# A change to a kernel

A Trainium2 kernel in raw Bass. Each change is traced through the code before it is run; then its result is given, and at the end why.

## The inputs

From the reference program:

~~~python
kernel_name = 'mk_gps_d4_gnn_r16_1f8160'
~~~

The reference program's inputs, by name, type and shape:

~~~text
x: float32 [3125, 256]
src: int32 [50000]
dst: int32 [50000]
edge_weight: float32 [50000]
L0_gnn_W: float32 [256, 256]
L0_gnn_att_src: float32 [4, 64]
L0_gnn_att_dst: float32 [4, 64]
L0_gnn_bias: float32 [256]
L0_gnn_gamma: float32 [256]
L0_gnn_beta: float32 [256]
L0_mix_w_qkv: float32 [256, 768]
L0_mix_b_qkv: float32 [768]
L0_mix_kln_g: float32 [32]
L0_mix_kln_b: float32 [32]
L0_mix_vln_g: float32 [32]
L0_mix_vln_b: float32 [32]
L0_mix_w1: float32 [256, 256]
L0_mix_b1: float32 [256]
L0_mix_w2: float32 [256, 256]
L0_mix_b2: float32 [256]
L0_ffn_gate_w: float32 [256, 8]
L0_ffn_gate_b: float32 [8]
L0_ffn_W1: float32 [8, 256, 512]
L0_ffn_b1: float32 [8, 512]
L0_ffn_W2: float32 [8, 512, 256]
L0_ffn_b2: float32 [8, 256]
L1_gnn_c1_w1: float32 [256, 256]
L1_gnn_c1_b1: float32 [256]
L1_gnn_c1_w2: float32 [256, 256]
L1_gnn_c1_b2: float32 [256]
L1_gnn_c1_g: float32 [256]
L1_gnn_c1_b: float32 [256]
L1_gnn_bn1_g: float32 [256]
L1_gnn_bn1_b: float32 [256]
L1_gnn_c2_w1: float32 [256, 256]
L1_gnn_c2_b1: float32 [256]
L1_gnn_c2_w2: float32 [256, 256]
L1_gnn_c2_b2: float32 [256]
L1_gnn_c2_g: float32 [256]
L1_gnn_c2_b: float32 [256]
L1_gnn_bn2_g: float32 [256]
L1_gnn_bn2_b: float32 [256]
L1_mix_W_qkv: float32 [256, 384]
L1_mix_W_out: float32 [128, 256]
L1_mix_b_out: float32 [256]
L1_ffn_Wg: float32 [256, 8]
L1_ffn_bg: float32 [8]
L1_ffn_bias: float32 [8]
L1_ffn_W1: float32 [8, 256, 512]
L1_ffn_b1: float32 [8, 512]
L1_ffn_W2: float32 [8, 512, 256]
L1_ffn_b2: float32 [8, 256]
L2_gnn_W: float32 [256, 256]
L2_gnn_att_src: float32 [8, 32]
L2_gnn_att_dst: float32 [8, 32]
L2_gnn_bias: float32 [256]
L2_gnn_gamma: float32 [256]
L2_gnn_beta: float32 [256]
L2_mix_W_qkv: float32 [256, 768]
L2_mix_b_qkv: float32 [768]
L2_mix_W_out: float32 [256, 256]
L2_mix_b_out: float32 [256]
L2_ffn_attention_mask: float32 [8, 1, 1, 256]
L2_ffn_wr: float32 [256, 1]
L2_ffn_br: float32 [1]
L2_ffn_w1: float32 [256, 1024]
L2_ffn_b1: float32 [1024]
L2_ffn_w2: float32 [1024, 256]
L2_ffn_b2: float32 [256]
L3_gnn_W1: float32 [256, 512]
L3_gnn_b1: float32 [512]
L3_gnn_W2: float32 [512, 512]
L3_gnn_b2: float32 [512]
L3_gnn_W3: float32 [512, 256]
L3_gnn_b3: float32 [256]
L3_mix_wq: float32 [256, 256]
L3_mix_wk: float32 [256, 256]
L3_mix_wv: float32 [256, 256]
L3_mix_wo: float32 [256, 256]
L3_mix_bo: float32 [256]
L3_mix_ln_k_g: float32 [64]
L3_mix_ln_k_b: float32 [64]
L3_mix_ln_v_g: float32 [64]
L3_mix_ln_v_b: float32 [64]
L3_ffn_Wr: float32 [256, 8]
L3_ffn_br: float32 [8]
L3_ffn_ln_g: float32 [8, 256]
L3_ffn_ln_b: float32 [8, 256]
L3_ffn_W1: float32 [8, 256, 1024]
L3_ffn_b1: float32 [8, 1024]
L3_ffn_W2: float32 [8, 1024, 256]
L3_ffn_b2: float32 [8, 256]
~~~

## The kernel

This version passes the check below. Parts that the changes do not touch are left out, as marked.

~~~python
import numpy as np
import concourse.bass as bass
from concourse import mybir
from contextlib import ExitStack
F32 = mybir.dt.float32
BF16 = mybir.dt.bfloat16
U16 = mybir.dt.uint16
I32 = mybir.dt.int32
ALU = mybir.AluOpType
ACT = mybir.ActivationFunctionType
AX = mybir.AxisListType.X
N, D, E = 3125, 256, 50000
P, T = 125, 25
# ... lines 14 to 26 left out
    def put(self, name, *key, by=1):
        v = self.value[name] = self.value.get(name, 0) + by
        assert v < 32000, name
        if key:
            self.steps[key] = (name, v)
        return self.sem(name), by
    def land(self, name, *key):
        return self.put(name, *key, by=16)
    def of(self, *key):
        name, v = self.steps.get(key, ("none", 1))
        return self.sem(name), v
    def last(self, name):
        return self.sem(name), self.value[name]
# ... lines 40 to 50 left out
        before, self.held[i], self.where[key] = self.held[i], key, i
        return self.aps[i], before
    def of(self, *key):
        return self.aps[self.where.get(key, 0)]
# ... lines 55 to 62 left out
def bcast(v, n, k=1):
    s = list(v.shape)
    return v.unsqueeze(k).broadcast_to(s[:k] + [n] + s[k:])
# ... lines 66 to 68 left out
def program(nc, inp, out):
    ctx = ExitStack()
    book = Book(lambda name: ctx.enter_context(nc.semaphore(name)))
    put, land, of, last = book.put, book.land, book.of, book.last
    arena = ctx.enter_context(nc.sbuf_tensor("arena", [128, WORDS], F32))
    banks = Banks([ctx.enter_context(nc.psum_tensor(f"bank{i}", [128, 512], F32)) for i in range(8)])
    def at(off, *dims, p=P, dt=F32):
        n = int(np.prod(dims))
        words = n if dt in (F32, I32) else (n + 1) // 2
        assert off + words <= WORDS, (off, words)
        v = arena[0:p, off:off + words]
        if dt != F32:
            v = v.bitcast(dt)
            v = v[:, 0:n]
        if len(dims) == 2:
            v = v.rearrange("p (a b) -> p a b", a=dims[0])
        elif len(dims) == 3:
            v = v.rearrange("p (a b c) -> p a b c", a=dims[0], b=dims[1])
        return v
    def dd(name, shape, dt=F32):
        return nc.dram_tensor(name, shape, dt, kind="Internal").ap()
    def vec_n(name):
        src = inp[name] if len(inp[name].shape) == 1 else inp[name].rearrange("a b -> (a b)")
        return src.partition_broadcast(P)
# ... lines 93 to 96 left out
    def rest(e, k):
        e.drain().then_inc(book.sem("rest"), 1)
        e.wait_ge(book.sem("rest"), 5 * k)
        return k
# ... lines 101 to 170 left out
    def norm_tiles_dve(e, g, src, dst, by=None, between=None):
        for i, (t0, t1) in enumerate(HALVES):
# ... lines 173 to 190 left out
            for t in range(t0, t1):
                if t % 2 == 0:
                    e.tensor_scalar(dst[:, t, :], src[:, t, :], mv[:, t, 0:1], rs[:, t:t + 1], ALU.subtract,
                                    ALU.mult).then_inc(*put("norm_v", g, "tile", t))
    def norm_tiles_act(e, g, src, dst, between=None):
        for i, (t0, t1) in enumerate(HALVES):
# ... lines 197 to 201 left out
            for t in range(t0, t1):
                if t % 2:
                    e.activation(dst[:, t, :], src[:, t, :], ACT.Identity, bias=rs2[:, t:t + 1],
                                 scale=rs[:, t:t + 1]).then_inc(*put("norm_s", g, "tile", t))
# ... lines 206 to 263 left out
    def lin_n_pe(e, g, srcT, k, W, f, tiles, f0=0, bias=None, sem="lin_p", lo=0, hi=8):
        for t in tiles:
# ... lines 266 to 268 left out
            odd = bias is not None and t % 2
# ... lines 270 to 272 left out
            if odd:
                ins = e.matmul(ps[0:P, 0:f], ones[0:1, 0:P], bias, start=False, stop=True)
# ... lines 275 to 332 left out
        for ps, before in pair:
# ... lines 334 to 364 left out
    def l0_keys_dve(e):
        g = "m0"
        e.wait_ge(*of(g, "loads"))
        for i in range(2):
            for v in (m0W[i].rearrange("p k (h c) -> p (k h) c", c=32), m0b[i].rearrange("p (h c) -> p h c", c=32)):
# ... lines 370 to 373 left out
                settle(e, e.tensor_tensor(v, v, bcast(s, 32, 2), ALU.subtract), "mix_v", g, "weights", i)
# ... lines 375 to 389 left out
        def scale(u):
# ... lines 391 to 396 left out
        for u in range(len(UNITS) + 2):
# ... lines 398 to 401 left out
            if u > 1:
                scale(u - 2)
# ... lines 404 to 454 left out
    def l0_queries_act(e):
        g = "m0"
        for ci, (n0, w) in enumerate(CH):
            for oo in range(2):
# ... lines 459 to 462 left out
                e.activation(m0qc[ci % 2][:, oo, 0:w], banks.of(g, "q", ci, oo)[:, 0:w], ACT.Identity,
                             bias=m0bq[:, oo:oo + 1]).then_inc(*put("mix_s", g, "q", ci, oo))
            for oo in range(2):
# ... lines 466 to 469 left out
                e.activation(m0hc[ci % 2][:, oo, 0:w], banks.of(g, "h", ci, oo)[:, 0:w], ACT.Gelu,
                             bias=m0b1[:, oo:oo + 1]).then_inc(*put("mix_s", g, "h", ci, oo))
# ... lines 472 to 598 left out
    def l3_weights_dve(e):
        e.wait_ge(*of("m3", "loads"))
        for W in m3W[1:]:
# ... lines 602 to 604 left out
            settle(e, e.tensor_tensor(v, v, bcast(m3mean, 64, 2), ALU.subtract), "mix_v", "m3", "centred")
        e.tensor_tensor(X, X, bcast(m3bo, T), ALU.add).then_inc(*put("mix_v", "m3", "biased"))
    def l3_mix_dve(e):
# ... lines 608 to 616 left out
        def scale(u):
# ... lines 618 to 630 left out
        for u in range(len(UNITS)):
            yield from spread(u)
            yield from scale(u)
# ... lines 634 to 677 left out
        ps, before = banks.take(g, "ctx", **HIGH)
# ... lines 679 to 711 left out
    def l1_mix_act(e):
# ... lines 713 to 718 left out
        for t in range(T):
# ... lines 720 to 722 left out
            if t == 8:
                e.wait_ge(*of(g, "max"))
                e.activation(m1kT, m1kT, ACT.Exp, bias=m1sm[:, 0:1], accum_out=m1sm[:, 1:2]).then_inc(
# ... lines 726 to 790 left out
    def l2_mix_sp(e):
        e.dma_start(m2W, mat(inp["L2_mix_W_qkv"])).then_inc(*land("mix_w"))
        e.dma_start(m2b, inp["L2_mix_b_qkv"][0:512].partition_broadcast(P)).then_inc(*land("mix_w"))
        e.dma_start(m2bv, inp["L2_mix_b_qkv"][512:768].partition_broadcast(128)).then_inc(*land("mix_w"))
# ... lines 795 to 874 left out
    def l2_mix_act(e):
        g = "m2"
        def keys(b):
# ... lines 878 to 890 left out
            for j, t in enumerate(ts):
                yield c + 13 + 2 * j
                e.wait_ge(*of(g, "kcoef", b))
                e.activation(m2k[t % 10], m2k[t % 10], ACT.Square, bias=m2var[:, t:t + 1], scale=m2inv[:, t:t + 1]).then_inc(
# ... lines 895 to 904 left out
        def queries(ci):
# ... lines 906 to 911 left out
            for j in range(n):
                yield c_q(ci) + 24 + j
                e.wait_ge(*of(g, "qcoef", ci))
                e.activation(q[j], q[j], ACT.Square, bias=var[:, j:j + 1], scale=inv[:, j:j + 1]).then_inc(
# ... lines 916 to 923 left out
            for j in range(n):
                yield c_q(ci) + 39 + j
                e.wait_ge(*of(g, "qscale", ci))
                e.activation(q[j], q[j], ACT.Copy, scale=sc[:, j:j + 1]).then_inc(*put("mix_s", g, "qn", n0 // P + j))
# ... lines 928 to 934 left out
            for oo in range(2):
# ... lines 936 to 939 left out
                e.activation(m2vc[ci % 2][:, oo, 0:w], banks.of(g, "at", ci, oo)[:, 0:w], ACT.Identity,
                             bias=m2bvt[:, oo:oo + 1]).then_inc(*put("mix_s", g, "at", ci, oo))
# ... lines 942 to 1050 left out
    class Moe:
        def __init__(self, g, pre, hid, fn, kind, gate_w, biases, affine=False, last=False):
# ... lines 1053 to 1072 left out
            self.cnt, self.tl, self.st, self.CM = (at(o + 8 * i, *v, p=128) for i, v in enumerate(((8,), (8,), (8,), (8, T))))
# ... lines 1074 to 1077 left out
            self.sl, self.shi, self.slo = (at(o + i * 50, 2, T) for i in range(3))
# ... lines 1079 to 1102 left out
    def moe_sp(e, m):
# ... lines 1104 to 1124 left out
        def weights(k):
# ... lines 1126 to 1133 left out
            e.dma_start(m.b2[i], inp[m.pre + "_b2"][bass.ds(v, 1), :].rearrange("o f -> (o f)").partition_broadcast(128)
# ... lines 1135 to 1185 left out
        ps, before = banks.take(g, "rows_")
# ... lines 1187 to 1239 left out
    def moe_act(e, m):
# ... lines 1241 to 1246 left out
        for k in range(NT):
            b1 = m.W[k % 3][:, 2 * m.hid + m.hp * D:2 * m.hid + m.hp * D + m.hp]
            for oo in range(m.hp):
# ... lines 1250 to 1252 left out
                e.activation(m.H[k % 2][:, oo, :], banks.of(g, "h", k, oo)[:, 0:SLOTS], m.fn,
                             bias=b1[:, oo:oo + 1]).then_inc(*put("moe_a", g, "h", k, oo))
# ... lines 1255 to 1268 left out
    def moe_dve(e, m):
# ... lines 1270 to 1272 left out
        ps = banks.of(g, "logits")[0:P, 0:200].rearrange("p (t e) -> p t e", e=8)
# ... lines 1274 to 1276 left out
        if m.kind != "two":
            settle(e, e.tensor_reduce(m.mx, L, AX, ALU.max), "moe_v")
            settle(e, e.tensor_tensor(L, L, bcast(m.mx, 8, 2), ALU.subtract), "moe_v", g, "centred")
# ... lines 1280 to 1284 left out
        else:
            moe_top2(e, m, L)
            settle(e, e.tensor_tensor(L, L, bcast(m.m1, 8, 2), ALU.subtract), "moe_v", g, "centred")
# ... lines 1288 to 1306 left out
        settle(e, e.tensor_reduce(m.tl, m.CM, AX, ALU.add), "moe_v")
        settle(e, e.memset(m.st[:, 0:1], 0.0), "moe_v")
        settle(e, e.tensor_tensor_scan(m.st[:, 1:8], ones[:, 0:7], m.tl[:, 0:7], 0.0, ALU.mult, ALU.add), "moe_v")
# ... lines 1310 to 1315 left out
        for i, pick in enumerate((m.sel, m.o1)):
            settle(e, e.tensor_tensor(m.TM, pick, m.R, ALU.mult), "moe_v")
            settle(e, e.tensor_reduce(m.sl[:, i, :], m.TM, AX, ALU.add), "moe_v")
        settle(e, e.tensor_scalar(m.shi, m.sl, 1.0 / 128, -127.0 / 256, ALU.mult, ALU.add), "moe_v")
        settle(e, e.tensor_scalar(m.shi, m.shi, MAGIC, None, ALU.add), "moe_v")
        settle(e, e.tensor_scalar(m.shi, m.shi, MAGIC, None, ALU.subtract), "moe_v")
        settle(e, e.scalar_tensor_tensor(out=m.slo, in0=m.shi, scalar=-128.0, in1=m.sl, op0=ALU.mult, op1=ALU.add), "moe_v")
# ... lines 1323 to 1331 left out
        ps = banks.of(g, "rows_")
        e.wait_ge(*of(g, "partmm", 1))
        e.tensor_scalar(m.rno, ps[:, 0:64], 1.0, None, ALU.subtract).then_inc(*put("moe_v"))
# ... lines 1335 to 1396 left out
    def l2_ffn_sp(e):
# ... lines 1398 to 1400 left out
        e.dma_start(f2row, row_of(0, 0, N).partition_broadcast(P)).then_inc(*land("row", "f2", "row"))
# ... lines 1402 to 1404 left out
        ps, before = banks.take(g, "wT")
# ... lines 1406 to 1430 left out
    def l2_ffn_act(e):
        g = "f2"
        for ci, (n0, w) in enumerate(CH):
            for oo in range(8):
# ... lines 1435 to 1437 left out
                e.activation(f2H[ci % 2][:, oo, 0:w], banks.of(g, "h", ci, oo)[:, 0:w], ACT.Gelu_apprx_tanh,
                             bias=f2b1[:, oo:oo + 1]).then_inc(*put("half_s", g, "h", ci, oo))
# ... lines 1440 to 1446 left out
        e.memset(f2r, 0.0).then_inc(*put("half_v"))
        e.tensor_tensor(X, X, XN, ALU.add).then_inc(*put("half_v"))
        e.wait_ge(*of(g, "row"))
        n = 0
        for ci, (n0, w) in enumerate(CH):
            t0, t1 = n0 // P, (n0 + w) // P
            for t in range(t0, t1):
                sc, lo, hi = f2wN[:, t:t + 1], t * P, (t + 1) * P
                e.wait_ge(*last("half_v"))
                if t:
                    e.tensor_scalar(f2jk[:, 0:lo], f2row[:, 0:lo], sc, None, ALU.is_ge, ALU.add,
                                    accum_out=f2r[:, 0, t:t + 1]).then_inc(*put("half_v"))
                e.wait_ge(*last("half_v"))
                e.tensor_scalar(f2jk[:, lo:N], f2row[:, lo:N], sc, None, ALU.is_gt, ALU.add,
                                accum_out=f2r[:, 1, t:t + 1]).then_inc(*put("half_v"))
                e.wait_ge(*last("half_v"))
                e.scalar_tensor_tensor(out=f2jk[:, lo:hi], in0=f2row[:, lo:hi], scalar=sc, in1=tri, op0=ALU.is_equal,
                                       op1=ALU.mult, accum_out=f2r[:, 2, t:t + 1]).then_inc(*put("half_v"))
            e.wait_ge(*last("half_v"))
            r0 = f2r[:, 0, t0:t1]
            settle(e, e.tensor_tensor(r0, r0, f2r[:, 1, t0:t1], ALU.add), "half_v")
            settle(e, e.tensor_tensor(r0, r0, f2r[:, 2, t0:t1], ALU.add), "half_v")
            settle(e, e.tensor_scalar(r0, r0, 1560.5, None, ALU.is_lt), "half_v")
            settle(e, e.tensor_tensor(f2cf[:, t0:t1], r0, f2wN[:, t0:t1], ALU.mult), "half_v")
            for t in range(t0, t1):
                y = f2Y[n % 2]
                n += 1
                e.wait_ge(*of(g, "ymm", t))
                settle(e, e.tensor_tensor(y, banks.of(g, "y", t)[0:P, 0:D], f2b2, ALU.add), "half_v", g, "y", t)
                e.scalar_tensor_tensor(out=X[:, t, :], in0=y, scalar=f2cf[:, t:t + 1], in1=X[:, t, :], op0=ALU.mult,
                                       op1=ALU.add).then_inc(*put("half_v", g, "x", "done", t))
    KC = 416
    NB, PB = 400, 40
    ROWS = KC // 4
    eidx, edl, ew = at(Q0, KC, p=128, dt=I32), at(Q0 + 416, KC, p=128), at(Q0 + 832, KC, p=128)
    etid, etidi = at(Q0 + 1248, KC, p=128), at(Q0 + 1664, KC, p=128, dt=I32)
    efirst = at(Q0 + 2080, KC, p=128)
    sRf, sRb = at(Q0 + 2496, 512, p=ROWS), at(Q0 + 3008, 512, p=ROWS)
    sB = [at(Q0 + 3520 + ROWS * i, ROWS, p=8) for i in range(4)]
    ncnt, nempty, ndinv = at(Q0 + 3936, T), at(Q0 + 3961, T), at(Q0 + 3986, T)
    J128 = at(Q0 + 4011, 128, p=128)
    eTK = at(Q0 + 4139, KC, p=T, dt=BF16)
    iotaL, iotaP = at(Q0 + 4347, P, p=128), at(Q0 + 4472, 1, p=128)
    J104 = J128[0:ROWS, 128 - ROWS:128]
    VAL = at(42000, NB, 6, p=128)
    ADR = at(44400, NB, p=128, dt=I32)
    p0 = XN0
    pSI, pDI = at(p0, NB, dt=I32), at(p0 + 400, NB, dt=I32)
    pT, pL, pW = at(p0 + 800, NB), at(p0 + 1200, NB), at(p0 + 1600, NB)
    pSLOT, pC1 = at(p0 + 2500, NB), at(p0 + 2900, NB)
    pSLOT_K = at(p0 + 2500, KC, p=128)
    pCS, pNCH, pTOT, pUP, pBASE = (at(p0 + 3600 + 32 * i, T, p=128) for i in range(5))
    pROW = [at(p0 + 4056 + 250 * i, 4, 125, p=100, dt=BF16) for i in range(3)]
    pCT, pNS = at(p0 + 2500, NB), at(p0 + 2900, NB)
    pONES = at(p0 + 4806, 4, 125, p=100, dt=BF16)
    pHC = [at(p0 + 5060 + 250 * i, 500, dt=BF16) for i in range(2)]
    pIDB = at(p0 + 5560, P, dt=BF16)
    pS0 = at(p0 + 5640, T, PB + 1, dt=BF16)
# ... lines 1505 to 1512 stand in the diff
    pJK = [at(41700 + 63 * i, P, dt=BF16) for i in range(4)]
    pJS = [at(40600 + 25 * i, 2, T, dt=BF16) for i in range(4)]
    SPARE = 128 - P
    REC = dd("REC", [128 * KC + SPARE * NB, 6])
# ... lines 1517 to 1522 stand in the diff
        e.iota(ADR, pattern=[[SPARE, NB]], base=128 * KC - P, channel_multiplier=1).then_inc(*put("prep_g"))
        e.iota(etidi, pattern=[[1, KC]], base=0, channel_multiplier=0).then_inc(*put("prep_g", "p", "iotas"))
        e.memset(J128, 0.0).then_inc(*put("prep_g"))
        e.wait_ge(*last("prep_g"))
# ... lines 1527 to 1535 stand in the diff
                if b == 0:
                    e.wait_ge(*of("p", "padded"))
            if b > 7:
                e.wait_ge(*of("p", "moved", b - 8))
            e.indirect_dma_start(out=REC[:, :], out_offset=bass.IndirectOffsetOnAxis(ap=ADR[:, b:b + 1], axis=0),
                                 in_=VAL[:, b, :], in_offset=None).then_inc(*land("sort%d" % (b % 8), "p", "moved", b))
        for i in range(8):
            e.wait_ge(*of("p", "moved", NB - 1 - i))
    def edges_sp(e):
        e.dma_start(pDI, inp["dst"].rearrange("(p b) -> p b", b=NB)).then_inc(*land("edges", "p", "targets"))
        e.dma_start(pSI, inp["src"].rearrange("(p b) -> p b", b=NB)).then_inc(*land("edges"))
        e.dma_start(pW, inp["edge_weight"].rearrange("(p b) -> p b", b=NB)).then_inc(
            *land("edges", "p", "edges"))
        for a, b in SPANS:
            e.dma_start(X[a:b], rows(inp["x"], P)[a:b]).then_inc(*land("x", "x"))
    def prep_sp(e):
        e.wait_ge(*of("p", "pad"))
        e.dma_start(REC[0:128 * KC, :].rearrange("(p k) c -> p (k c)", p=128), pPAD.rearrange("p k c -> p (k c)")).then_inc(
            *land("prep_pad", "p", "padded"))
        e.wait_ge(*of("p", "one"))
        e.dma_start(LIFT[2].rearrange("(q r) c -> r q c", r=100), pONES).then_inc(*land("prep_rows", "p", "rows"))
        for i, dsts in enumerate(((LROW,), (LIFT[1], LIFT[3]), (LIFT[0], LIFT[4]))):
            e.wait_ge(*of("p", "rowout", i))
# ... lines 1559 to 1565 stand in the diff
                e.wait_ge(*of("p", "onehot", j - 2))
            if r == 0:
                bs = slice(i * PB, (i + 1) * PB)
                if i == 0:
# ... lines 1570 to 1580 stand in the diff
        for i, src in enumerate((pL, pCT, pNS)):
            ps, before = banks.take("p", "rowout", i, lo=0, hi=7)
            if before:
                e.wait_ge(*of(*before))
            if i:
                e.wait_ge(*of("p", "lifts"))
            for q in range(4):
                ins = e.transpose(ps[0:100, q * 125:(q + 1) * 125], src[:, q * 100:(q + 1) * 100], ident[0:P, 0:P])
            ins.then_inc(*put("prep_p", "p", "rowmm", i))
        e.wait_ge(*of("p", "st"))
        all_, before = banks.take("p", "count", lo=7, hi=8)
        if before:
            e.wait_ge(*of(*before))
        def count(c):
            e.wait_ge(*of("p", "small", c))
            e.matmul(all_[0:P, 0:500], pIDB, pHC[c % 2], start=(c == 0), stop=(c == NB // 20 - 1)).then_inc(
                *put("prep_p", "p", "countmm", c))
        for c in range(NB // 20):
            ps, before = banks.take("p", "hist", c, lo=0, hi=7)
            if before:
# ... lines 1601 to 1607 stand in the diff
        count(NB // 20 - 1)
        e.wait_ge(*of("p", "count"))
        for key, lhs in (("tot", ones[0:P, :]), ("up", upper)):
            ps, before = banks.take("p", key, lo=0, hi=7)
            if before:
                e.wait_ge(*of(*before))
            e.matmul(ps[0:lhs.shape[1], 0:T], lhs, ncnt, start=True, stop=True).then_inc(*put("prep_p", "p", key + "mm"))
        for n in range(NB // 2):
            i, r = n // 20, n % 20
            if r == 0:
                e.wait_ge(*of("p", "lifted", i))
                e.wait_ge(*of("p", "lo", i))
            if n > 7:
                e.wait_ge(*of("p", "pairs", n - 8))
            for j in range(2):
                b = 2 * r + j
                ins = e.matmul(banks.aps[n % 8][0:P, 175 * j:175 * j + 175], pZ[i % 2][:, b, :], pX[i % 2][:, b, :],
                               start=True, stop=True)
            ins.then_inc(*put("prep_p", "p", "pairsmm", n))
    def prep_act(e):
        for i in range(3):
            e.wait_ge(*of("p", "rowmm", i))
            e.activation(pROW[i].rearrange("p q c -> p (q c)"), banks.of("p", "rowout", i)[0:100, 0:500], ACT.Copy).then_inc(
# ... lines 1631 to 1636 stand in the diff
            h = banks.of("p", "hist", c)[0:P, 0:500]
            e.activation(pHC[c % 2], h, ACT.Copy).then_inc(*put("prep_s", "p", "small", c))
            e.activation(pHB[c // 2][:, :, 1 + c % 2 * 20:21 + c % 2 * 20], h.rearrange("p (j t) -> p t j", t=T), ACT.Copy).then_inc(
                *put("prep_s", "p", "hist", c))
        e.wait_ge(*of("p", "deg"))
        e.activation(ndinv, ndinv, ACT.Sqrt).then_inc(*put("prep_s", "p", "root"))
        e.wait_ge(*of("p", "blank"))
        for i in range(NB // PB):
            e.wait_ge(*of("p", "scan", i))
            if i > 1:
                e.wait_ge(*of("p", "pairsmm", 20 * i - 21))
            e.activation(pX[i % 2][0:P, :, 0:T], pHB[i][:, :, 0:PB].rearrange("p t b -> p b t"), ACT.Copy
                         ).then_inc(*put("prep_s", "p", "hi", i))
    def prep_dve(e):
        for v in (iotaL, iotaP):
# ... lines 1652 to 1665 stand in the diff
            ins.then_inc(*put("prep_v"))
        e.wait_ge(*last("prep_v"))
        def split(val, t, l, key):
            settle(e, e.tensor_scalar(t, val, 0.008, -0.496, ALU.mult, ALU.add), "prep_v")
            settle(e, e.tensor_scalar(t, t, MAGIC, None, ALU.add), "prep_v")
            settle(e, e.tensor_scalar(t, t, MAGIC, None, ALU.subtract), "prep_v")
            settle(e, e.scalar_tensor_tensor(out=l, in0=t, scalar=-125.0, in1=val, op0=ALU.mult, op1=ALU.add), "prep_v",
                   "p", key)
        split(VAL[0:P, :, 5], pT, pL, "tl")
        settle(e, e.tensor_scalar(pCT, pT, -12.0, None, ALU.add), "prep_v")
        settle(e, e.scalar_tensor_tensor(out=pNS, in0=pCT, scalar=-0.5, in1=pCT, op0=ALU.mult, op1=ALU.mult),
# ... lines 1677 to 1692 stand in the diff
                e.wait_ge(*of("p", "piece", j))
                if i > 1:
                    e.wait_ge(*of("p", "pairsmm", 20 * i - 21))
                bs = slice(20 * r, 20 * r + 20)
                e.tensor_scalar(pX[i % 2][0:P, bs, 2 * T:], pLR[r], iotaP[0:P, :], None, ALU.is_equal).then_inc(*put("prep_v"))
                e.tensor_scalar(pZ[i % 2][0:P, bs, :], pLR[r], iotaP[0:P, :], None, ALU.is_equal).then_inc(
                    *put("prep_v", "p", "onehot", j))
        def scan(i):
            if i < NB // PB:
                v = pHB[i].rearrange("p t b -> p (t b)")
                settle(e, e.tensor_copy(pHB[i][:, :, 0], pHB[i - 1][:, :, PB] if i else pBASE[0:P, :]), "prep_v")
                settle(e, e.tensor_tensor_scan(v, pS0.rearrange("p t b -> p (t b)"), v, 0.0, ALU.mult, ALU.add), "prep_v",
                       "p", "scan", i)
        def low(i):
            if i < NB // PB:
                x = pX[i % 2]
                e.wait_ge(*of("p", "hi", i))
                e.tensor_tensor(x[0:P, :, T:2 * T], pHB[i][:, :, 0:PB].rearrange("p t b -> p b t"),
                                x[0:P, :, 0:T], ALU.subtract).then_inc(*put("prep_v", "p", "lo", i))
        e.wait_ge(*of("p", "hist", NB // 20 - 1))
        e.wait_ge(*of("p", "countmm", NB // 20 - 1))
        settle(e, e.tensor_reduce(ncnt, banks.of("p", "count")[0:P, 0:500].rearrange("p (j t) -> p t j", t=T), AX, ALU.add),
               "prep_v", "p", "count")
        e.tensor_scalar(nempty, ncnt, 0.0, None, ALU.is_equal).then_inc(*put("prep_v"))
        e.tensor_scalar(ndinv, ncnt, 1.0, None, ALU.add).then_inc(*put("prep_v", "p", "deg"))
        e.wait_ge(*of("p", "totmm"))
        settle(e, e.tensor_scalar(pNCH, banks.of("p", "tot")[:, 0:T], 1.0 / 128, 127.0 / 256, ALU.mult, ALU.add), "prep_v",
               "p", "tot")
        settle(e, e.tensor_scalar(pNCH, pNCH, MAGIC, None, ALU.add), "prep_v")
        settle(e, e.tensor_scalar(pNCH, pNCH, MAGIC, None, ALU.subtract), "prep_v")
        settle(e, e.tensor_tensor_scan(pCS, ones[:, 0:T], pNCH, 0.0, ALU.mult, ALU.add), "prep_v")
        e.wait_ge(*of("p", "upmm"))
        settle(e, e.tensor_copy(pUP[0:P, :], banks.of("p", "up")[0:P, 0:T]), "prep_v", "p", "up")
        settle(e, e.tensor_tensor(pTOT, pCS, pNCH, ALU.subtract), "prep_v")
        settle(e, e.scalar_tensor_tensor(out=pBASE[0:P, :], in0=pTOT[0:P, :], scalar=128.0, in1=pUP[0:P, :], op0=ALU.mult,
                                         op1=ALU.add), "prep_v")
        scan(0)
# ... lines 1730 to 1742 stand in the diff
                e.wait_ge(*of("p", "pairs", n - 2))
            for j in range(2):
                b, ps, o = 2 * n + j, banks.aps[n % 8][0:P, :], 175 * j
                e.scalar_tensor_tensor(out=pJK[2 * (n % 2) + j], in0=ps[:, o + 50:o + 175], scalar=1.0, in1=tri,
                                       op0=ALU.is_ge, op1=ALU.mult, accum_out=pRANK[:, b:b + 1])
                ins = e.scalar_tensor_tensor(out=pJS[2 * (n % 2) + j], in0=ps[:, o:o + 50].rearrange("p (s t) -> p s t", t=T),
                                             scalar=1.0, in1=bcast(pST[:, b, :], 2), op0=ALU.mult, op1=ALU.mult,
                                             accum_out=pSLOT[:, b:b + 1])
            ins.then_inc(*put("prep_v", "p", "pairs", n))
            if r % 10 == 9:
                bs = slice(n // 10 * 20, n // 10 * 20 + 20)
                s, c1 = pSLOT[:, bs], pC1[:, bs]
                e.wait_ge(*last("prep_v"))
                settle(e, e.tensor_tensor(s, s, pRANK[:, bs], ALU.add), "prep_v")
                settle(e, e.tensor_scalar(c1, s, 1.0 / 128, -127.0 / 256, ALU.mult, ALU.add), "prep_v")
                settle(e, e.tensor_scalar(c1, c1, MAGIC, None, ALU.add), "prep_v")
                settle(e, e.tensor_scalar(c1, c1, MAGIC, None, ALU.subtract), "prep_v")
                settle(e, e.scalar_tensor_tensor(out=s, in0=c1, scalar=-128.0, in1=s, op0=ALU.mult, op1=ALU.add), "prep_v")
                settle(e, e.scalar_tensor_tensor(out=s, in0=s, scalar=float(KC), in1=c1, op0=ALU.mult, op1=ALU.add), "prep_v")
                settle(e, e.tensor_copy(ADR[0:P, bs], s), "prep_v", "p", "address", n // 10)
        e.wait_ge(*of("p", "root"))
        e.reciprocal(ndinv, ndinv).then_inc(*put("prep_v"))
        settle(e, e.tensor_copy(pSLOT_K, etid), "prep_v")
        settle(e, e.tensor_scalar(etid, pSLOT_K, pCS[:, 0:1], None, ALU.is_ge), "prep_v")
        for t in range(1, T - 1):
            settle(e, e.scalar_tensor_tensor(out=etid, in0=pSLOT_K, scalar=pCS[:, t:t + 1], in1=etid, op0=ALU.is_ge,
                                             op1=ALU.add), "prep_v")
        settle(e, e.tensor_scalar(eTK, etid[0:T, :], iotaP[0:T, :], None, ALU.is_equal), "prep_v", "p", "tiles")
    r0 = XN0
    rREC = at(r0, KC, 6, p=128)
    rDST, rPREV, rNEXT = (at(r0 + 2496 + 512 * i, 512, p=ROWS) for i in range(3))
    rROW = [at(r0 + 4032 + 256 * i, 512, p=ROWS, dt=BF16) for i in range(3)]
    rNEb = at(r0 + 4800, KC, p=128)
    rB = [at(r0 + 5216 + 8 * i, 8, p=ROWS) for i in range(4)]
    rEDGE = at(r0 + 5256, 2, p=1)
    def order_sp(e):
        e.dma_start(rREC.rearrange("p k c -> p (k c)"), REC[0:128 * KC, :].rearrange("(p k) c -> p (k c)", p=128)).then_inc(
            *land("order", "o", "rec"))
        e.wait_ge(*of("o", "edge"))
        e.dma_start(DSTR[:, 0:1], rEDGE[:, 0:1]).then_inc(*land("order_e"))
        e.dma_start(DSTR[:, 512 * ROWS + 1:512 * ROWS + 2], rEDGE[:, 1:2]).then_inc(*land("order_e"))
        e.wait_ge(*of("o", "row", 3))
        e.dma_start(DSTR[:, 1:512 * ROWS + 1].rearrange("o (r j) -> (o r) j", j=512), rDST).then_inc(
            *land("order_e", "o", "dst"))
        e.wait_ge(*of("o", "dst"))
        e.dma_start(rPREV, DSTR[:, 0:512 * ROWS].rearrange("o (r j) -> (o r) j", j=512)).then_inc(*land("order_n"))
        e.dma_start(rNEXT, DSTR[:, 2:512 * ROWS + 2].rearrange("o (r j) -> (o r) j", j=512)).then_inc(
            *land("order_n", "o", "near"))
        for i, dst in enumerate((SLR, STR, DLR)):
            e.wait_ge(*of("o", "row", i))
            e.dma_start(dst, rROW[i]).then_inc(*land("order_r", "o", "rows"))
        e.wait_ge(*of("o", "rows"))
        e.wait_ge(*of("o", "near"))
    def order_pe(e):
        e.wait_ge(*of("o", "rec"))
        v = rREC.rearrange("p (r g) c -> p g r c", g=4)
        for i, c in enumerate((3, 4, 1, 5)):
            ps, before = banks.take("o", "row", i)
# ... lines 1801 to 1804 left out
            ins.then_inc(*put("order_p", "o", "rowmm", i))
# ... lines 1806 to 1813 left out
        ps, before = banks.take("o", "rb")
# ... lines 1815 to 1822 left out
        ps, before = banks.take("o", "ends2")
# ... lines 1824 to 1829 left out
    def order_act(e):
        for i in range(3):
            e.wait_ge(*of("o", "rowmm", i))
            e.activation(rROW[i], banks.of("o", "row", i)[0:ROWS, :], ACT.Copy).then_inc(*put("order_s", "o", "row", i))
    def order_dve(e):
# ... lines 1835 to 1840 left out
        e.wait_ge(*of("o", "rowmm", 3))
# ... lines 1842 to 1891 left out
    def pass_pe(e, m, steps=None, room=None):
        upto = beside(steps)
        for k in range(KC):
# ... lines 1895 to 1898 left out
            e.wait_ge(*of(m.g, "onehot", k))
# ... lines 1900 to 1916 left out
    def pass_dve(e, m, steps=None):
        upto = beside(steps)
        offs = []
        def onehot(k):
            if k < KC:
                if k >= SRING:
                    e.wait_ge(*of(m.g, "summed", k - SRING))
                if m.weight is None:
                    ins = e.tensor_scalar(m.S[k % SRING], iotaL, edl[:, k:k + 1], None, ALU.is_equal)
                else:
                    ins = e.tensor_scalar(m.S[k % SRING], iotaL, edl[:, k:k + 1], m.weight[:, k:k + 1], ALU.is_equal,
                                          ALU.mult)
                ins.then_inc(*put("pass_v", m.g, "onehot", k))
# ... lines 1930 to 1945 left out
        onehot(0)
        onehot(1)
        lag = 2 if m.heads else 1
        for k in range(KC + lag):
            upto(k)
            onehot(k + 2)
# ... lines 1952 to 2000 left out
    def source_loads_sp(e, a):
        e.dma_start(a.W[:, :, 0:D], mat(inp[a.pre + "_W"])).then_inc(*land("gat_w"))
        for v, name in zip(a.att, ("_att_src", "_att_dst")):
            e.dma_start(v, inp[a.pre + name].rearrange("a b -> (a b)").partition_broadcast(128)).then_inc(
# ... lines 2005 to 2042 left out
    def logits_sp(e, a):
        for i in range(KC // 16):
# ... lines 2045 to 2050 left out
            for j, src in enumerate((SLR, DLR, STR)):
                if j == 2:
                    e.wait_ge(*of(a.g, "blank", i % 3))
                w = (128, 128, 32)[j]
                e.dma_start(a.pieces[i % 3][j][0:w], src.rearrange("r j -> (r j)")[i * 2048:(i + 1) * 2048].partition_broadcast(
                    w)).then_inc(*land("logit_p%d" % (i % 3), a.g, "piece", i))
# ... lines 2057 to 2080 left out
    def logits_pe(e, a):
        H, HT = a.H, a.H * T
        per = 512 // HT - (1 if H == 4 else 0)
        for i in range(KC // 16):
            sl, dl, st = (v[0:P] for v in a.pieces[i % 3])
            e.wait_ge(*of(a.g, "hots", i))
            e.wait_ge(*of(a.g, "sources", i))
            for c in range(16 // per):
# ... lines 2089 to 2091 left out
                for j in range(per):
                    k = c * per + j
                    o = ps[:, j * HT:(j + 1) * HT]
                    for s in range(3):
                        e.matmul(o, sl[:, k * 128:(k + 1) * 128], a.as3[s], start=(s == 0), stop=False)
# ... lines 2097 to 2109 left out
    def logits_act(e, a):
        for i in range(KC // 16):
            v = a.pieces[i % 3][0][0:P]
            e.wait_ge(*of(a.g, "piece", i))
            e.activation(v, v, ACT.Abs, bias=iotaP[0:P, :], scale=-1.0).then_inc(*put("logit_a", a.g, "apart", i))
            e.wait_ge(*of(a.g, "apart", i))
            e.activation(v, v, ACT.Relu, bias=1.0, scale=-1.0).then_inc(*put("logit_a", a.g, "sources", i))
# ... lines 2117 to 2123 left out
    def spread_dve(e, a):
        H = a.H
        settle(e, e.tensor_copy(pIDB2[:, 0:P], ident[0:P, 0:P]), "logit_v")
        for i, src in enumerate((a.asN, a.adN, a.slN)):
            settle(e, e.tensor_copy(a.hi[i], src), "logit_v")
            settle(e, e.tensor_tensor(a.tmp, src, a.hi[i], ALU.subtract), "logit_v")
            settle(e, e.tensor_copy(a.mid[i], a.tmp), "logit_v")
            settle(e, e.tensor_tensor(a.lo[i], a.tmp, a.mid[i], ALU.subtract), "logit_v", a.g, "parts")
        for s in range(3):
            e.tensor_copy(a.as3[s], (a.hi, a.mid, a.lo)[s][0].rearrange("p h t -> p (h t)")).then_inc(*put("logit_v"))
        e.tensor_scalar(a.big.rearrange("p (h t) -> p h t", t=T), bcast(iotaL[0:P, 0:T], H), iotaP[0:P, :], -BIG,
# ... lines 2135 to 2144 left out
    def logits_dve(e, a):
        H, HT = a.H, a.H * T
        per = 512 // HT - (1 if H == 4 else 0)
        def hots(i):
            if i < KC // 16:
                e.wait_ge(*of(a.g, "piece", i))
# ... lines 2151 to 2154 left out
        for n in range(3):
            if n == 2:
                e.wait_ge(*of(a.g, "table"))
            e.memset(a.pieces[n][2], 0.0).then_inc(*put("logit_v", a.g, "blank", n))
# ... lines 2159 to 2184 left out
    def largest_pe(e, a):
        H = a.H
        e.wait_ge(*of(a.g, "logits"))
        for h in range(H):
            v = a.ds_[:, :, H + h].rearrange("p (r g) -> p g r", g=4)
            for i in range(2):
# ... lines 2191 to 2198 left out
                ins.then_inc(*put("big_p", a.g, "rowmm", i, h))
# ... lines 2200 to 2213 left out
        ps, before = banks.take(a.g, "in", 2)
# ... lines 2215 to 2248 left out
    def largest_dve(e, a):
# ... lines 2250 to 2253 left out
        for h in range(H):
            for i in range(2):
                e.wait_ge(*of(a.g, "rowmm", i, h))
# ... lines 2257 to 2286 left out
        for h in range(H):
# ... lines 2288 to 2291 left out
            settle(e, e.tensor_tensor(a.ex[:, h, :], a.as_[:, :, h], f, ALU.subtract), "big_v", a.g, "less", h)
# ... lines 2293 to 2310 left out
    def join_dve(e, a):
# ... lines 2312 to 2314 left out
        sl = a.slN.rearrange("p h t -> p t h")
        v = acc[:, :, 0:W].rearrange("p t (h c) -> p t h c", c=C + 1)
        settle(e, e.tensor_tensor(den, sl, bcast(nempty, H, 2), ALU.mult), "join_v")
        settle(e, e.tensor_tensor(den, den, acc[:, :, W:W + H], ALU.add), "join_v")
        settle(e, e.tensor_tensor(exs, sl, den, ALU.subtract), "join_v", a.g, "own")
# ... lines 2320 to 2401 left out
    def conv_pe(e, g, src, wa, wb, bias, ready=None, steps=None):
        e.wait_ge(*of(*(("c1", "loads") if ready else (g, "weights"))))
        for ci, (n0, w) in enumerate(CH):
# ... lines 2405 to 2407 left out
            lin_n_pe(e, g, src, 2, wa, D, range(n0 // P, (n0 + w) // P), bias=bias[0:1, :], sem="conv_p")
# ... lines 2409 to 2449 left out
    def conv_act(e, g, bb):
        for t in range(1, T, 2):
            e.wait_ge(*of(g, "mm", t))
            e.activation(c1h[:, t, :], banks.of(g, "out", t)[0:P, 0:D], ACT.Relu).then_inc(*put("conv_s", g, "relu", t))
# ... lines 2454 to 2456 left out
        for ci, (n0, w) in enumerate(CH):
# ... lines 2458 to 2462 left out
            for oo in range(2):
                e.wait_ge(*of(g, "secondmm", ci, oo))
                e.activation(c1h2[:, oo, n0:n0 + w], banks.of(g, "second", ci, oo)[:, 0:w], ACT.Identity,
                             bias=bb[:, oo:oo + 1]).then_inc(*put("conv_s", g, "second", ci, oo))
# ... lines 2467 to 2479 left out
    def coef_dve(e, g, gg, bb):
# ... lines 2481 to 2489 left out
        settle(e, e.tensor_tensor(bnsh, bb, bnsh, ALU.subtract), "conv_v", g, "coef")
# ... lines 2491 to 2494 left out
    def pieces_act(e, g):
        coef_act(e, g)
        for k in range(2):
            for j, (c0, c1) in enumerate(PIECES):
                v = c1h2[:, k, CH[c0][0]:sum(CH[c1 - 1])]
                e.activation(v, v, ACT.Relu, bias=bnsh[:, k:k + 1], scale=bnsc[:, k:k + 1]).then_inc(
                    *put("conv_s", g, "done", k, j))
    def chunks_act(e, g):
        coef_act(e, g)
        for ci, (n0, w) in enumerate(CH):
            v = c1h2[:, 0, n0:n0 + w]
            e.activation(v, v, ACT.Relu, bias=bnsh[:, 0:1], scale=bnsc[:, 0:1]).then_inc(
# ... lines 2507 to 2551 left out
    def l1_gnn_act(e):
# ... lines 2553 to 2558 left out
        for ci, (n0, w) in enumerate(CH):
            for k in range(2):
                v = c1h2[:, k, n0:n0 + w]
                e.wait_ge(*of("c1", "plus", k, ci))
                e.activation(v, v, ACT.Relu, bias=bnsh[:, k:k + 1]).then_inc(*put("conv_s", "c1", "resid", k, ci))
# ... lines 2564 to 2588 left out
    def scaled_act(e, g, dst, f):
        for t in range(1, T, 2):
            e.wait_ge(*of(g, "mm", t))
            e.activation(dst[:, t, :], banks.of(g, "out", t)[0:P, 0:f], ACT.Copy, scale=ndinv[:, t:t + 1]).then_inc(
# ... lines 2593 to 2640 left out
    def l3_gnn_act(e):
        l3_mix_act(e)
        for ci, (n0, w) in enumerate(CH):
# ... lines 2644 to 2648 left out
            for oo in range(4):
                e.wait_ge(*of("d3a", "tmm", ci, oo))
                e.activation(d3hT[:, oo, n0:n0 + w], banks.of("d3a", "t", ci, oo)[:, 0:w], ACT.Tanh,
                             bias=d3b1[:, oo:oo + 1]).then_inc(*put("deg_s", "d3a", "t", ci, oo))
        scaled_act(e, "d3c", d3acc2, 512)
        for ci, (n0, w) in enumerate(CH):
            for kk in range(4):
                e.wait_ge(*of("d3c", "turn", ci, kk))
                e.activation(d3hT[:, kk, n0:n0 + w], banks.of("d3c", "h", ci, kk)[:, 0:w], ACT.Tanh,
                             bias=d3b2[:, kk:kk + 1]).then_inc(*put("deg_s", "d3c", "h", ci, kk))
# ... lines 2659 to 2697 left out
    moes = [Moe("f0", "L0_ffn", 512, ACT.Gelu, "all", "L0_ffn_gate_w", ["L0_ffn_gate_b"]),
            Moe("f1", "L1_ffn", 512, ACT.Relu, "two", "L1_ffn_Wg", ["L1_ffn_bg", "L1_ffn_bias"]),
# ... lines 2700 to 2831 left out
        r = rest(e, r + 1)
        pass_begin_dve(e, gats[0].run)
        pass_dve(e, gats[0].run, [l0_queries_dve(e)])
        r = rest(e, r + 1)
        join_dve(e, gats[0])
        norm_dve(e, "n0f", lambda t: ("a0", "joined", t // 5))
        r = rest(e, r + 1)
        moe_dve(e, moes[0])
        norm_dve(e, "n1", lambda t: ("f0", "x", "done", t))
        r = rest(e, r + 1)
        l1_gnn_dve(e)
        norm_dve(e, "n1f", lambda t: ("c1", "out", t))
        r = rest(e, r + 1)
        moe_dve(e, moes[1])
        source_weights_dve(e, gats[1])
        norm_dve(e, "n2", lambda t: ("f1", "x", "done", t))
        r = rest(e, r + 1)
        source_dve(e, gats[1])
        r = rest(e, r + 1)
        spread_dve(e, gats[1])
        logits_dve(e, gats[1])
        largest_dve(e, gats[1])
        r = rest(e, r + 1)
        pass_begin_dve(e, gats[1].run)
        pass_dve(e, gats[1].run, l2_mix_dve(e))
        r = rest(e, r + 1)
        join_dve(e, gats[1])
        norm_dve(e, "n2f", lambda t: ("a2", "joined", t // 5))
        r = rest(e, r + 1)
        l2_ffn_dve(e)
        norm_dve(e, "n3", lambda t: ("f2", "x", "done", t), lambda: l3_rows_dve(e))
        r = rest(e, r + 1)
        l3_gnn_dve(e)
        norm_dve(e, "n3f", lambda t: ("d3", "out", t))
        r = rest(e, r + 1)
        moe_dve(e, moes[2])
    def gpsimd_program(e):
        consts_pool(e)
        r = rest(e, 1)
        prep_pool(e)
        r = rest(e, r + 1)
        r = rest(e, r + 1)
        r = rest(e, r + 1)
        pass_pool(e, gats[0].run, (gats[0].g, "table"))
        r = rest(e, r + 1)
        r = rest(e, r + 1)
        moe_pool(e, moes[0])
        r = rest(e, r + 1)
        l1_gnn_pool(e)
        r = rest(e, r + 1)
        moe_pool(e, moes[1])
        r = rest(e, r + 1)
        r = rest(e, r + 1)
        r = rest(e, r + 1)
        pass_pool(e, gats[1].run, (gats[1].g, "table"))
        r = rest(e, r + 1)
        r = rest(e, r + 1)
        r = rest(e, r + 1)
        l3_gnn_pool(e)
# ... lines 2891 to 2898 stand in the diff
        l0_keys_sp(e)
        l0_queries_sp(e)
        fence(e, 2)
        source_loads_sp(e, gats[0])
        source_sp(e, gats[0])
        r = rest(e, r + 1)
        order_sp(e)
        r = rest(e, r + 1)
        logits_sp(e, gats[0])
        r = rest(e, r + 1)
        rows_sp(e, gats[0])
        r = rest(e, r + 1)
        gate_sp(e, moes[0])
        r = rest(e, r + 1)
        l1_first_sp(e)
        moe_sp(e, moes[0])
        r = rest(e, r + 1)
        gate_sp(e, moes[1])
        l1_gnn_sp(e)
        r = rest(e, r + 1)
        source_loads_sp(e, gats[1])
        moe_sp(e, moes[1])
        r = rest(e, r + 1)
        source_sp(e, gats[1])
        r = rest(e, r + 1)
        logits_sp(e, gats[1])
        r = rest(e, r + 1)
        l2_mix_sp(e)
        rows_sp(e, gats[1], ("m2", "mm", T - 1))
        r = rest(e, r + 1)
        l2_ffn_loads_sp(e)
        r = rest(e, r + 1)
        l2_ffn_sp(e)
        table_sp(e, "d3a", TAB, d3acc, lambda t: ("d3a", "u", t))
        r = rest(e, r + 1)
        gate_sp(e, moes[2])
        l3_gnn_sp(e)
        r = rest(e, r + 1)
        moe_sp(e, moes[2])
        e.wait_ge(*last("out"))
    count = Count()
    for step in (tensor_program, scalar_program, vector_program, gpsimd_program, sync_program):
        step(count)
    book.restart()
    banks.restart()
    with ctx:
        block = ctx.enter_context(nc.Block())
        @block.tensor
        def _(e):
            tensor_program(e)
        @block.scalar
        def _(e):
            scalar_program(e)
        @block.vector
        def _(e):
            vector_program(e)
        @block.gpsimd
        def _(e):
# ... lines 2957 to 2963 left out
def _layout(inputs):
    arrays = {}
    for name, value in inputs.items():
        a = np.asarray(value)
        if name in _UNUSED:
            continue
# ... lines 2970 to 2973 left out
        elif name == "L0_mix_b_qkv":
# ... lines 2975 to 2977 left out
        elif name in _DERIVED:
# ... lines 2979 to 3001 left out
~~~

## The check

Each version is built for the chip and then run in the instruction-level simulator with its race detector on. The run must end, and the outputs must be finite and agree with the reference within bounds. A version can fail by a data race, a semaphore race, a deadlock, NaN or inf, wrong values, a read of memory that it has not written, or a refusal by the build. The simulator fills memory that was never written with NaN and refuses most reads of bytes that still belong to an earlier tile. The race detector takes semaphore waits and drains, with what follows from them, as order. Queue order serves between TensorE's matmuls and transposes, except in the row-tile case below; on another engine it does not order a compute instruction's write after an earlier compute instruction's read, whatever the distance. It also counts as data races, when nothing orders them, two engines on one PSUM bank and 32-partition quadrant, reads included; two matmuls from different row tiles of one tiling mode into one bank and quadrant; and two Pool instructions in which different Q7 cores both read or both write the same 16 partitions, the cores being counted from each operand's start partition. A wait on an engine's compute instruction covers its earlier compute instructions. Most reads of SBUF or PSUM bytes last written under another tensor's name are refused, padding included.

## Change 1, to the kernel above

~~~diff
--- before.py
+++ after.py
@@ -1505,8 +1505,9 @@
     pST = at(p0 + 6600, NB, T, dt=BF16)
     pX = [at(p0 + 11600 + 3500 * i, PB, 2 * T + P, p=128, dt=BF16) for i in range(2)]
     pLR = [at(p0 + 18600 + 1250 * i, 20, P, dt=BF16) for i in range(2)]
+    pD = [at(p0 + 15100 + 1250 * i, 20, P, dt=BF16) for i in range(2)]
     pHB = [at(p0 + 21390 + 1025 * i, T, PB + 1) for i in range(NB // PB)]
-    pSL = [at(p0 + 31640 + 1250 * i, 20, P, dt=BF16) for i in range(2)]
+    pSL = [at(p0 + 31640 + 1250 * i, 20, P, dt=BF16) for i in range(3)]
     pZ = [at(p0 + 31640 - 31640 * i, PB, P, p=128, dt=BF16) for i in range(2)]
     pPAD = at(p0 + 31640, KC, 6, p=128)
     pRANK = at(41300, NB)
@@ -1517,6 +1518,8 @@
     LROW, LIFT = dd("LROW", [NB, P], BF16), dd("LIFT", [5, NB, P], BF16)
     SLR, STR, DLR = (dd(n, [ROWS, 512], BF16) for n in ("SLR", "STR", "DLR"))
     DSTR = dd("DSTR", [1, 512 * ROWS + 2])
+    def buffer(c):
+        return pSL[2 if c % 4 == 2 else (c - (c + 1) // 4) % 2]
     def prep_pool(e):
         e.iota(iotaL.bitcast(I32), pattern=[[1, P]], base=0, channel_multiplier=0).then_inc(*put("prep_g"))
         e.iota(iotaP.bitcast(I32), pattern=[[1, 1]], base=0, channel_multiplier=1).then_inc(*put("prep_g"))
@@ -1527,9 +1530,26 @@
         e.affine_select(out=J128, in_=J128, compare_op=ALU.not_equal, fill=1.0, base=-127, pattern=[[1, 128]],
                         channel_multiplier=1).then_inc(*put("prep_g", "p", "J"))
         e.memset(pONES, 1.0).then_inc(*put("prep_g", "p", "one"))
-        for x in pX:
-            e.wait_ge(*last("prep_g"))
-            e.memset(x[96:128, :, 0:2 * T], 0.0).then_inc(*put("prep_g", "p", "blank"))
+        e.wait_ge(*last("prep_g"))
+        e.memset(pX[0][96:128, :, 0:2 * T], 0.0).then_inc(*put("prep_g"))
+        e.memset(pPAD, 0.0).then_inc(*put("prep_g"))
+        e.memset(pS0, 1.0).then_inc(*put("prep_g"))
+        e.wait_ge(*last("prep_g"))
+        e.memset(pS0[:, :, 0], 0.0).then_inc(*put("prep_g"))
+        e.memset(pPAD[:, :, 1], -1.0).then_inc(*put("prep_g"))
+        e.memset(pPAD[:, :, 5], -1.0).then_inc(*put("prep_g", "p", "pad"))
+        e.wait_ge(*of("p", "tl"))
+        for i, c in enumerate(range(2, NB // 20, 4)):
+            if i > 1:
+                e.wait_ge(*of("p", "sl", c - 8))
+            e.tensor_tensor(pD[i % 2], bcast(iotaL[0:P, :], 20), bcast(pL[:, c * 20:(c + 1) * 20], P, 2),
+                            ALU.subtract).then_inc(*put("prep_g", "p", "apart", c))
+        e.wait_ge(*of("p", "sl", 18))
+        e.memset(pX[1][96:128, :, 0:2 * T], 0.0).then_inc(*put("prep_g", "p", "blank"))
+        e.wait_ge(*of("p", "rowmm", 2))
+        e.memset(pSLOT, 0.0).then_inc(*put("prep_g"))
+        e.wait_ge(*of("p", "histmm", 18))
+        e.memset(pRANK, 0.0).then_inc(*put("prep_g", "p", "sums"))
         for b in range(NB):
             if b % 20 == 0:
                 e.wait_ge(*of("p", "address", b // 20))
@@ -1559,7 +1579,12 @@
             for dst in dsts:
                 e.dma_start(dst.rearrange("(q r) c -> r q c", r=100), pROW[i]).then_inc(*land("prep_rows", "p", "rows"))
         e.wait_ge(*of("p", "rows"))
-        e.wait_ge(*of("p", "blank"))
+        def piece(j):
+            r = j % 2
+            e.dma_start(pLR[r], LROW[j * 20:(j + 1) * 20, :].partition_broadcast(P)).then_inc(
+                *land("prep_b%d" % r, "p", "piece", j))
+        piece(0)
+        piece(1)
         for j in range(NB // 20):
             i, r = j // 2, j % 2
             if j > 1:
@@ -1570,11 +1595,13 @@
                     e.wait_ge(*of("p", "histmm", NB // 20 - 1))
                 elif i > 1:
                     e.wait_ge(*of("p", "pairsmm", 20 * i - 21))
+                if i == 0:
+                    e.wait_ge(*of("p", "blank"))
                 e.dma_start(pZ[i % 2][P:P + 3], LIFT[0:3, bs, :]).then_inc(*land("prep_z%d" % (i % 2)))
                 e.dma_start(pX[i % 2][P:P + 3, :, 2 * T:], LIFT[2:5, bs, :]).then_inc(
                     *land("prep_z%d" % (i % 2), "p", "lifted", i))
-            e.dma_start(pLR[r], LROW[j * 20:(j + 1) * 20, :].partition_broadcast(P)).then_inc(
-                *land("prep_b%d" % r, "p", "piece", j))
+            if j > 1:
+                piece(j)
         e.wait_ge(*of("x"))
     def prep_pe(e):
         e.wait_ge(*of("p", "tl"))
@@ -1601,7 +1628,7 @@
                 e.wait_ge(*of(*before))
             e.wait_ge(*of("p", "sl", c))
             for j in range(20):
-                ins = e.matmul(ps[0:P, j * T:(j + 1) * T], pSL[c % 2][:, j, :], pST[:, c * 20 + j, :], start=True, stop=True)
+                ins = e.matmul(ps[0:P, j * T:(j + 1) * T], buffer(c)[:, j, :], pST[:, c * 20 + j, :], start=True, stop=True)
             ins.then_inc(*put("prep_p", "p", "histmm", c))
             if c:
                 count(c - 1)
@@ -1631,6 +1658,14 @@
                 *put("prep_s", "p", "rowout", i))
         e.activation(pIDB, ident[0:P, 0:P], ACT.Copy).then_inc(*put("prep_s"))
         for c in range(NB // 20):
+            if c % 4 == 0:
+                d = pD[c // 4 % 2]
+                e.wait_ge(*of("p", "apart", c + 2))
+                e.activation(d, d, ACT.Abs).then_inc(*put("prep_s", "p", "distance", c + 2))
+                e.wait_ge(*of("p", "distance", c + 2))
+                if c:
+                    e.wait_ge(*of("p", "histmm", c - 2))
+                e.activation(pSL[2], d, ACT.Relu, bias=1.0, scale=-1.0).then_inc(*put("prep_s", "p", "sl", c + 2))
             e.wait_ge(*of("p", "histmm", c))
             if c > 1:
                 e.wait_ge(*of("p", "countmm", c - 2))
@@ -1652,14 +1687,8 @@
             e.wait_ge(*of("p", "iotas"))
             settle(e, e.tensor_copy(v, v.bitcast(I32)), "prep_v")
         e.tensor_copy(etid, etidi).then_inc(*put("prep_v"))
-        e.memset(pPAD, 0.0).then_inc(*put("prep_v"))
         e.memset(VAL, 0.0).then_inc(*put("prep_v"))
-        e.memset(pRANK, 0.0).then_inc(*put("prep_v"))
-        e.memset(pS0, 1.0).then_inc(*put("prep_v"))
         e.wait_ge(*last("prep_v"))
-        e.memset(pS0[:, :, 0], 0.0).then_inc(*put("prep_v"))
-        e.memset(pPAD[:, :, 1], -1.0).then_inc(*put("prep_v"))
-        e.memset(pPAD[:, :, 5], -1.0).then_inc(*put("prep_v", "p", "pad"))
         e.wait_ge(*of("p", "edges"))
         for c, src in ((5, pDI), (2, pW), (0, pSI)):
             ins = e.tensor_copy(VAL[0:P, :, c], src)
@@ -1677,16 +1706,16 @@
                "prep_v", "p", "lifts")
         e.tensor_tensor(pST, bcast(iotaL[0:P, 0:T], NB), bcast(pT, T, 2), ALU.is_equal).then_inc(*put("prep_v", "p", "st"))
         for c in range(NB // 20):
-            if c > 1:
-                e.wait_ge(*of("p", "histmm", c - 2))
+            if c % 4 == 2:
+                continue
+            if c > 2:
+                e.wait_ge(*of("p", "histmm", c - (2 if c % 4 == 1 else 3)))
             elif c == 0:
                 e.wait_ge(*of("p", "padded"))
-            e.tensor_tensor(pSL[c % 2], bcast(iotaL[0:P, :], 20), bcast(pL[:, c * 20:(c + 1) * 20], P, 2),
+            e.tensor_tensor(buffer(c), bcast(iotaL[0:P, :], 20), bcast(pL[:, c * 20:(c + 1) * 20], P, 2),
                             ALU.is_equal).then_inc(*put("prep_v", "p", "sl", c))
         split(VAL[0:P, :, 0], VAL[0:P, :, 4], VAL[0:P, :, 3], "sltl")
         e.tensor_copy(VAL[0:P, :, 1], pL).then_inc(*put("prep_v"))
-        e.wait_ge(*of("p", "rowmm", 2))
-        e.memset(pSLOT, 0.0).then_inc(*put("prep_v"))
         def onehot(j):
             i, r = j // 2, j % 2
             if i < NB // PB:
@@ -1730,13 +1759,14 @@
         onehot(0)
         onehot(1)
         low(0)
+        e.wait_ge(*of("p", "sums"))
         for n in range(NB // 2):
             i, r = n // 20, n % 20
-            if r == 0:
+            if r == 10:
                 scan(i + 1)
-            elif r in (4, 8):
-                onehot(2 * i + 1 + r // 4)
-            elif r == 12:
+            elif r in (12, 14):
+                onehot(2 * i - 4 + r // 2)
+            elif r == 16:
                 low(i + 1)
             e.wait_ge(*of("p", "pairsmm", n))
             if n > 1:
@@ -2891,8 +2921,8 @@
         r = rest(e, r + 1)
         moe_pool(e, moes[2])
     def sync_program(e):
+        r = rest(e, 1)
         edges_sp(e)
-        r = rest(e, 1)
         prep_sp(e)
         clear_sp(e)
         fence(e, 1)
~~~

### Trace

1. The hunks in order.
- Layout: new `pD[0..1]` at p0+15100 and p0+16350; `pSL` grows to three buffers; new `buffer(c)`.
- `prep_pool`: takes the `pPAD`, `pS0`, `pSLOT`, `pRANK` memsets; computes `pD` by subtract; blanks `pX[1]` late; keys "pad", "apart", "blank", "sums" on `prep_g`.
- `prep_sp`: pieces 0 and 1 of `pLR` go first; the "blank" wait moves into `i == 0`.
- `prep_pe`: histogram matmuls read `buffer(c)`.
- `prep_act`: Abs on `pD`, Relu into `pSL[2]`, key "sl" c+2 on `prep_s`.
- `prep_dve`: memsets removed; skips c%4==2; new "histmm" waits; waits "sums"; `scan`, `onehot`, `low` move to r = 10, 12, 14, 16.
- `sync_program`: `edges_sp` moves after `rest(e, 1)`.

2. Layout, in words from p0. `pD[i]` is 20×125 bf16 = 1250 words: 15100–16350 and 16350–17600, inside `pX[1]` (15100–18600). `pSL[2]` is 34140–35390. `pPAD` is 416×6 = 2496 words, 31640–34136; `pZ[0]` is 31640–34140. So `pSL[2]` begins where `pZ[0]` ends. `XN0` is left out, so its distance to the absolute 40600 of `pJS` cannot be formed. All views are of the one tensor `arena`.

3. `buffer(c)`: c = 0,1,2,3,4,5,6,7,8 gives 0, 1, 2, 0, 1, 0, 2, 1, 0; c=19 gives (19−5)%2 = 0. The previous user of the same buffer: c=3←0, 4←1, 5←3, 7←4, 8←5, 19←16. The DVE wait is c−2 for c%4==1 and c−3 otherwise: 3→0, 4→1, 5→3, 7→4, 8→5, 19→16. All match. c=1 has no wait of its own, but follows the "padded" wait at c=0 on the same queue, which covers `pPAD` under `pSL[0]` and `pSL[1]`.

4. `pSL[2]`: ACT writes it at c = 0,4,…,16 for block c+2, after "histmm" c−2, the previous reader (2, 6, 10, 14). PE waits `of("p","sl",c)`, which resolves to `prep_s` for those c. Abs waits "apart"; Relu waits "distance". Deadlock? At c=0 ACT needs "apart" 2 (Pool needs "tl" from DVE), then "histmm" 0. At c=4 it needs "histmm" 2, which needs "sl" 2, issued at c=0. Pool at i=2 (c=10) waits "sl" 2, the last reader of `pD[0]`; i=4 (c=18) waits "sl" 10. Index check: ACT c=8 reads `pD[0]`, Pool i=2 wrote `pD[0]`. No cycle. Values: |iota − pL| ≤ 124 is exact in bf16, and Relu(1−d) is 1 only at d=0.

5. Pool memsets. `pPAD` whole, `pS0` whole, then `wait_ge(last("prep_g"))`, then the columns: ordered. `pPAD[:,:,1]` and `[:,:,5]` both start at partition 0, so the same cores write the same partitions. `pX[0][96:128]` starts at 96 and is unwaited against the `pPAD` memset, where cores counted from 96 differ from those counted from 0 on partitions 96–127. The check counts such a pair as a race when different Q7 cores both write the same 16 partitions. Read without a byte condition this pair qualifies; the bytes are disjoint (11600–15100 against 31640). This is a possible race that stays open. `pX[1][96:128]` follows the wait on "sl" 18, which follows from "apart" 18, so it is ordered after all earlier Pool work, `pD` included. The `pSLOT` memset next to it starts at partition 0 and covers 0–124; its wait "rowmm" 2 does not follow from "blank". It forms the same open pair.

6. The Pool subtract reads `iotaL` as fp32. DVE converts it in place at the head of `prep_dve` with `settle`; "tl" comes later on DVE and Pool waits on it. `pL` is written by "tl" itself. Operands are SBUF, legal for GpSimd. Whether the builder accepts broadcast inputs with a bf16 output there is not shown.

7. `pSLOT` (2500–2900) is `pCT`. Readers of `pCT`: the PE transpose, covered by "rowmm" 2, and DVE's `pNS` step, covered through "lifts", which PE waits on before "rowmm" 1. DVE's accumulations wait "sums". `pRANK` at 41300 waits "histmm" 18; whether it overlaps `pSL[2]` depends on `XN0`, and the last reader of `pSL[2]` is exactly "histmm" 18, which follows from "sl" 18. `pS0` readers: `scan(0)` follows "padded", which follows "pad". That closes it.

8. Removed DVE wait on "rowmm" 2. It ordered later DVE writes over `pL`, `pCT`, `pNS`. `pZ[1]` lies at 0–2500 over `pL` (1200–1600) and `pW`. DVE first writes it in `onehot(2)`, after "countmm" 19 and "sums", both later than "rowmm" 2. Pool's reads of `pL` end at "apart" 18, earlier than "sums". DVE's own reads precede `settle` steps. SP writes `pZ[1][125:128]`, partitions that `pL` does not occupy.

9. `prep_sp`. `piece(0)`, `piece(1)` write `pLR` (18600–21100), overlapping no `pX`; each has its own semaphore `prep_b0`, `prep_b1`. They wait "rows". For j>1 the "onehot" j−2 wait precedes `piece(j)`. The i=0 lift waits "histmm" 19 and "blank". The `pX[1][125:128]` lift at i=1 comes later on the same queue; `pD` holds partitions 0–124 only. DVE writes `pX[1][0:P, bs, 50:]` over `pD` in `onehot(2)`: after "sums", which follows "sl" 18. ACT's "hi" writes wait "blank".

10. The moved schedule. r=12 gives `onehot(2i+2)`, r=14 gives `onehot(2i+3)`, the same indices as before. At i=0, n=12: `onehot(2)` needs piece 2, for which SP needs "onehot" 0 and the lift of i=1 (no pairs wait). At i=1, n=32: `onehot(4)` waits "pairsmm" 19, long met. `scan(i+1)` at r=10, ACT "hi" i+1 waits "pairsmm" 20(i+1)−21, `low(i+1)` at r=16 waits "hi". PE at n=20(i+1) needs "lifted", "lo": "lo" follows both onehots on DVE. PE runs at most 8 ahead of "pairs"; DVE at n=16 needs nothing from PE beyond n≤16. At i=9 the calls are guarded by `i < NB // PB`. Pool reaches "address" only after "sums", which depends on nothing in the pairs loop.

11. `edges_sp` after `rest(e, 1)`: consumers wait "edges" or "x". Whether any engine waits on these before its first `rest` lies in lines left out; `gpsimd_program` shows only `consts_pool` there. The loads gain order against the first phase.

12. The removed `memset(pRANK)` and `memset(pS0)` sat before a `wait_ge(last("prep_v"))` that remains and still orders `memset(VAL)` before the copies into `VAL`.

13. Weighing. Buffer rotation, reuse of `pX[1]` by `pD`, and the waits all close. What remains is the pair of Pool memsets with different start partitions from step 5: `pX[0][96:128]` followed at once by `pPAD`, and `pX[1][96:128]` followed by `pSLOT`. The removed block put `wait_ge(last("prep_g"))` before each `pX` memset, but none is printed directly after the last one. The Trainium skill (GPSIMD Engine Reference) describes the hazard as a read of partitions another core wrote, which needs shared data; these pairs share no bytes. The riskiest new access with shared bytes is the `pX[1]` blank over `pD`, closed by `e.wait_ge(*of("p", "sl", 18))`. The forecast is a pass, with the Pool pairs as the main risk.

Verdict before the run: it passes the check (chance of passing: 62 in 100).

### Result

The version failed with a data race.

~~~text
RaceCondition: Serialization hazard (Pool instruction with Q7 core 0 writing SBUF partitions 96-111 then Pool instruction with Q7 core 6 writing SBUF partitions 96-111): the earlier instruction is Pool instruction #38 and engine Pool is only synchronized with Pool instructions through #37 when the current instruction issues; two Q7 cores both reading, or both writing, the same 16 SBUF partitions at the same time can corrupt data and hang the Pool engine (seen on trn2 hardware). Make the Pool engine wait for the earlier instruction's completion before it issues the current one.
Earlier instruction:
I-81233 :  PL Memset wait:S[prep_g]>=7 out=[dt.bfloat16@arena_set+9866400:[[102400, 32], [175, 40], [1, 50]]] mode=Const constant=0  update:S[prep_g]++1
Current instruction:
I-81234 :  PL Memset out=[dt.float32@arena_set+38040:[[51200, 128], [1, 2496]]] mode=Const constant=0  update:S[prep_g]++1
~~~

## Trying a fix

Step 5 found it: instruction #38 is the `pX[0][96:128]` memset, core 0 on partitions 96-111; the current one is `pPAD`, core 6. Partitions suffice, not bytes. Each blank needs a `prep_g` wait behind it, also before `pSLOT`, where step 5 named the same pair.

~~~diff
--- before.py
+++ after.py
@@ -1533,4 +1533,5 @@
         e.wait_ge(*last("prep_g"))
         e.memset(pX[0][96:128, :, 0:2 * T], 0.0).then_inc(*put("prep_g"))
+        e.wait_ge(*last("prep_g"))
         e.memset(pPAD, 0.0).then_inc(*put("prep_g"))
         e.memset(pS0, 1.0).then_inc(*put("prep_g"))
@@ -1548,4 +1549,5 @@
         e.memset(pX[1][96:128, :, 0:2 * T], 0.0).then_inc(*put("prep_g", "p", "blank"))
         e.wait_ge(*of("p", "rowmm", 2))
+        e.wait_ge(*last("prep_g"))
         e.memset(pSLOT, 0.0).then_inc(*put("prep_g"))
         e.wait_ge(*of("p", "histmm", 18))
~~~

Each new wait counts increments of Pool instructions already issued, so it closes its pair and cannot deadlock. The message's offset 38040 puts p0 at 6400, so `pSL[2]` spans 40540-41790 and overlaps `pJS`, `pRANK` and part of `pJK`; their writes follow "histmm" 18, directly or through "sums". The remaining risk is a fault in left-out lines, such as a wait on the moved edge loads before the first rest. A pass is expected. Chance of passing: 84 in 100.

The patched version passed the check.

The run confirms that the two `prep_g` waits suffice in the check; it was not on a chip. The patch cures the fault: `pPAD`, `pS0`, `pSLOT` and `pRANK` now follow the blank before them. It gives up only the overlap of each blank with the next memset. The `pSLOT` hunk was not tested alone. Moving the `pX[0]` blank down to just before the `pX[1]` blank would also cure the first pair.

## Why change 1 failed

The deciding rule is the check's: two Pool instructions that no wait or drain orders race when different Q7 cores both read or, as here, both write the same 16 partitions, the cores being counted from each operand's start, whether or not bytes are shared.

In the kernel before the change, each `pX` blank followed a `prep_g` wait, both blanks started at one partition, and the next Pool work waited on "address", which follows "hi" and so "blank".

The message says that corruption and a hang were seen on trn2.

The trace in hindsight. Step 5 had the pair, and granted that "Read without a byte condition this pair qualifies", yet left it as "a possible race that stays open". The check's rule names partitions and cores and has no byte condition, and the two lines stand next to each other with no wait between them, so the rule already decided the verdict.

Step 13 went wrong by weighing that rule against "these pairs share no bytes". It leaned on the skill page's read of another core's data, whereas the check also counts two writes. It named the Pool pairs as the main risk and still forecast a pass.

The list of pairs was short as well: `e.memset(pS0, 1.0)` against the `pX[0]` blank, and `e.memset(pRANK, 0.0)` against the `pX[1]` blank, differ in start partition in the same way, and in the failing version no wait covered the blank. The patched version orders these too, since each of its waits stands ahead of both later memsets. The buffer rotation of step 3 and the waits of step 4 hold on recount.

To carry over. When instructions are moved onto the Pool queue, compare the start partitions of each two Pool compute instructions that no wait or drain orders, neighbours or not. Where they differ so that different cores both read or both write the same 16 partitions, the check needs an explicit Pool drain between them or a wait that covers the earlier instruction's completion, directly or through another engine, even if the bytes are disjoint.
